# A change to a kernel

A Trainium2 kernel in raw Bass. Each change is traced through the code before it is run; then its result is given, and at the end why.

## The inputs

The reference program's inputs, by name, type and shape:

~~~text
x: float32 [6250, 256]
src: int32 [200000]
dst: int32 [200000]
L0_gnn_w1: float32 [256, 256]
L0_gnn_b1: float32 [256]
L0_gnn_g1: float32 [256]
L0_gnn_bt1: float32 [256]
L0_gnn_wg: float32 [512, 512]
L0_gnn_bg: float32 [512]
L0_gnn_gg: float32 [512]
L0_gnn_btg: float32 [512]
L0_gnn_w2: float32 [256, 512]
L0_gnn_b2: float32 [256]
L0_gnn_g2: float32 [256]
L0_gnn_bt2: float32 [256]
L0_ffn_Wr: float32 [256, 8]
L0_ffn_br: float32 [8]
L0_ffn_W1: float32 [8, 256, 256]
L0_ffn_b1: float32 [8, 256]
L0_ffn_g1: float32 [8, 256]
L0_ffn_be1: float32 [8, 256]
L0_ffn_m1: float32 [8, 256]
L0_ffn_v1: float32 [8, 256]
L0_ffn_W2: float32 [8, 256, 256]
L0_ffn_b2: float32 [8, 256]
L0_ffn_g2: float32 [8, 256]
L0_ffn_be2: float32 [8, 256]
L0_ffn_m2: float32 [8, 256]
L0_ffn_v2: float32 [8, 256]
L0_ffn_Wo: float32 [8, 256, 256]
L0_ffn_bo: float32 [8, 256]
~~~

## The kernel

This version passes the check below. Parts that the changes do not touch are left out, as marked.

~~~python
from contextlib import ExitStack
import numpy as np
import concourse.bass as bass
from concourse import mybir
F32 = mybir.dt.float32
F32R = mybir.dt.float32r
BF16 = mybir.dt.bfloat16
I32 = mybir.dt.int32
ALU = mybir.AluOpType
ACT = mybir.ActivationFunctionType
AXX = mybir.AxisListType.X
P = 128
N = 6250
C = 256
KC = C // P
E = 200000
NE = 8
NT = -(-N // P)
TPC = 7
NCH = NT // TPC
CW = TPC * P
NP = NT * P
TAIL = N - (NT - 1) * P
CUT = 512
PIECES = ((0, CUT), (CUT, CW - CUT))
LASTP = ((0, CUT), (CUT, CW - CUT - (NP - N)))
HW = CW // 2
NG = 7
GS = (8, 8, 6, 6, 6, 6, 6)
GO = tuple(sum(GS[:g]) for g in range(NG + 1))
STEPS = GO[NG]
ROUNDS = 34
WIN = ROUNDS * STEPS
NPE = 4
PSLOT = STEPS - NPE
PG = ROUNDS - 2
# ... lines 37 to 42 stand in the diff
IDB = 6
GM = 4
LASTW = E - (P - 1) * WIN
Q = WIN // 4
FIRSTG, BLOCKG = 3 * NG, 4
LOOKS = BLOCKG * NT
EARLY = 2 * NE + 5
NZ = 6
QUARTER = (0, 1, 3, 4)
PIECEW = 256
EPS = 1e-5
BN_EPS = 0.001
NEG = -1.0e37
# ... lines 56 to 60 left out
STEPN = NE * (NT // TPC)
assert NCH * TPC == NT and WIN * P >= E and (P - 1) * WIN < E and 4 * Q == WIN and PG * NPE == P and SLOTS * NG == NT
assert all(n % 2 == 0 for n in GS) and PSLOT % 2 == 0
assert BLOCKG == 4 and FIRSTG + LOOKS == NG * (PK - 1) and PK % 2 == 0 and PK >= 2 * NE
class Plan:
# ... lines 66 to 69 left out
    def region(self, *names_sizes):
        at, out = self.base, {}
        for name, size in names_sizes:
            out[name] = at
            at += -(-size // 64) * 64
            assert at <= self.top, (name, at, self.top)
        return out, at
    def at(self, name, shape, dtype, offset):
        return self.nc.alloc_sbuf_tensor_at(name, shape, dtype, offset=offset)
def build(nc, io):
    ctx = ExitStack()
    with ctx:
        plan = Plan(nc)
# ... lines 83 to 88 left out
        runs = nc.dram_tensor("runs", (N + P * WIN, C), F32, kind="Internal").ap()
        wsp = nc.dram_tensor("wsp", (NE, P, 2 * EW), F32, kind="Internal").ap()
        srcT_d = nc.dram_tensor("srcT_d", (PG, NPE * P), F32, kind="Internal").ap()
        MAT = KC * NP * 4
        small = [("ident", P * 4), ("vecs", 2048), ("stats", 4 * 2 * NCH * 6 * 4), ("fine", 2048),
                 ("pos", NT * 4)]
        common, free0 = plan.region(*small)
# ... lines 96 to 99 left out
        pos_i = plan.at("pos_i", [P, NT], I32, common["pos"])
        def sub(base, *names_sizes):
            at, out = base, {}
            for name, size in names_sizes:
                out[name] = at
                at += -(-size // 64) * 64
                assert at <= plan.top, (name, at, plan.top)
            return out
# ... lines 108 to 123 left out
        assert n <= 512
# ... lines 125 to 127 left out
        def bdv(name, j):
            a, k = der[name]
            return vecs[:, bass.ds(j + a, 1)]
        ps = ctx.enter_context(nc.psum_tensor("ps", [P, 8, 512], F32))
# ... lines 132 to 155 left out
        def windows(eng, tile, dram, s):
            full = dram[0:(P - 1) * WIN].rearrange("(p w) -> p w", w=WIN)
            eng.dma_start(tile[0:112, :], full[0:112, :]).then_inc(s, 16)
            eng.dma_start(tile[112:P - 1, :], full[112:P - 1, :]).then_inc(s, 16)
            eng.dma_start(tile[P - 1:P, 0:LASTW], dram[(P - 1) * WIN:E].rearrange("(a w) -> a w", a=1)).then_inc(s, 16)
        def tile_of(arr, c, t):
            return arr[:, bass.ds(c * TPC + t, 1), :].rearrange("p a n -> p (a n)")
        def layer_stats(dve, arr, c, s_done):
            for t in range(TPC):
                dve.bn_stats(st1[:, t, :], tile_of(arr, c, t))
            dve.drain()
            for t in range(TPC):
                dve.bn_aggr(mv1[:, t, :], st1[:, t, :])
            dve.drain()
            dve.sem_inc(s_done, 1)
        def layer_apply(act, out, arr, c):
# ... lines 172 to 178 stand in the diff
        zf = plan.at("zf", [P, NCH, 2, TPC, C], F32, places["gT"])
        ring = plan.at("ring", [P, STEPS, C], F32, places["zT"])
        src_i = plan.at("src_i", [P, WIN], I32, places["src"])
        pen = plan.at("pen", [P, WIN], F32, places["pen"])
        assert GM * CW == 2 * TPC * C and STEPS * C * 4 <= MAT == NT * C * 4
        def z_hi(c):
            return zhl[:, c, 0, :, :]
        def z_lo(c):
            return zhl[:, c, 1, :, :]
        def z_all(c):
            return zf[:, c, 1, :, :]
        def high_place(c):
            return places["gT"] + c * GM * CW * 4
        x_all = plan.at("x_all", [P, NT, C], F32, places["zT"])
        h0c = plan.at("h0c", [P, TPC, C], F32, high_place(0))
        h0h = [plan.at(f"h0h{j}", [P, KC, CW], F32R, high_place(2 + j)) for j in range(2)]
        h0l = [plan.at(f"h0l{j}", [P, KC, CW], F32R, high_place(4 + j)) for j in range(2)]
        def h0_of(c):
            return h0c[:] if c == 0 else x_all[:, c * TPC:(c + 1) * TPC, :]
        w1r = plan.at("w1r", [P, KC, C], F32, high_place(6))
# ... lines 199 to 205 stand in the diff
        junk = plan.at("junk", [P, Q], BF16, p2["junk"])
        dig = plan.at("dig", [P, WIN], I32, places["acc"])
        sel = plan.at("sel", [P, 2, P], BF16, p2["sel"])
        iof = plan.at("iof", [P, P], F32, p2["iof"])
        w_from = plan.at("w_from", [P, NT], F32, p2["from"])
        w_upto = plan.at("w_upto", [P, NT], F32, p2["upto"])
        next_i = plan.at("next_i", [P, 1], I32, p2["next"])
        iota = plan.at("iota_i", [P, P], I32, places["part_hi"])
# ... lines 214 to 221 stand in the diff
        dst_i = plan.at("dst_i", [P, WIN], I32, places["oh"])
        assert WIN * 4 <= SLOTS * NPE * P * 4 and WIN * 4 <= KC * NPE * P * 4 + PW * 4
        rowg = plan.at("rowg", [P, C], F32, high_place(6) + 3 * KC * C * 4)
        b1r = plan.at("b1r", [P, C], F32, places["oh"] + 6272)
        b1h = plan.at("b1h", [P, C], F32R, places["oh"] + 6272 + C * 4)
        bb = plan.at("bb", [P, C], F32R, places["oh"] + 6272 + 2 * C * 4)
        one2 = plan.at("one2", [P, P], F32R, places["oh"] + 6272 + 3 * C * 4)
        assert 6272 >= WIN * 4 and 6272 + 3 * C * 4 + P * 4 <= SLOTS * NPE * P * 4
        first_len = fine[:, 500:501]
        dst0 = fine[:, 501:502]
        dstz = fine[:, 502:503]
        dstn = fine[:, 503:504]
# ... lines 234 to 248 left out
        def bn_moments(dve, blocks, s_var):
# ... lines 250 to 252 left out
            dve.sem_inc(s_var, 1)
# ... lines 254 to 268 left out
        def rows(dram, c, last):
            return dram[bass.ds(c * CW, CW), :].rearrange("(t p) n -> p t n", p=P)
        with nc.Block() as block:
            @block.sync
            def _(sp):
                sp.dma_start(w1r[:], io["w1T"]).then_inc(s_w1, 16)
                sp.dma_start(rowg[:], io["rows"][0:1, :].rearrange("a n -> (a n)").partition_broadcast(P)).then_inc(s_rg, 16)
                sp.dma_start(x_all[:, 0:TPC, :], rows(io["x"], 0, False)).then_inc(s_x[0], 16)
                sp.dma_start(b1r[:], io["rows"][1:2, :].rearrange("a n -> (a n)").partition_broadcast(P)).then_inc(s_rb, 16)
                sp.dma_start(vecs[:, 0:nvec], io["vecs"]).then_inc(s_vec, 16)
                for c in range(1, NCH - 1):
                    sp.dma_start(x_all[:, c * TPC:(c + 1) * TPC, :], rows(io["x"], c, False)).then_inc(s_x[c], 16)
                a = (NCH - 1) * CW
                sp.wait_ge(s_zero, 1)
                sp.dma_start(x_all[:, NT - TPC:NT - 1, :],
                             io["x"][a:a + (TPC - 1) * P, :].rearrange("(t p) n -> p t n", p=P)).then_inc(s_x[NCH - 1], 16)
                sp.dma_start(x_all[0:TAIL, NT - 1, :], io["x"][N - TAIL:N, :]).then_inc(s_x[NCH - 1], 16)
# ... lines 286 to 299 left out
            def _(pool):
# ... lines 301 to 308 left out
                windows(pool, dst_i, io["dst"], s_dst)
                with nc.allow_non_contiguous_dma(reason="127 single elements, once"):
                    pool.dma_start(next_i[0:P - 1, :], bass.AP(io["dst"].tensor, WIN, [[WIN, P - 1], [1, 1]])).then_inc(s_dst, 16)
                windows(pool, src_i, io["src"], s_src)
                pool.memset(ones[:], 1.0).then_inc(s_idn, 1)
                pool.memset(zr[:], 0.0)
                pool.iota(iota[:], pattern=[[1, P]], base=0, channel_multiplier=0)
                pool.iota(node_i[:], pattern=[[P, NT]], base=0, channel_multiplier=1)
# ... lines 317 to 353 left out
            def _(dve):
                dve.memset(x_all[96:P, NT - 1, :], 0.0).then_inc(s_zero, 1)
# ... lines 356 to 361 left out
                def norm(c):
# ... lines 363 to 368 left out
                    dve.sem_inc(s_rs, 1)
# ... lines 370 to 372 left out
                def penalties():
                    dve.wait_ge(s_dst, 64)
                    dve.tensor_tensor(pen[:, 1:WIN], dst_i[:, 1:WIN], dst_i[:, 0:WIN - 1], ALU.not_equal)
                    dve.memset(pen[:, 0:1], 1.0)
                    dve.tensor_copy(dst0, dst_i[:, 0:1])
                    dve.drain()
                    dve.tensor_scalar(pen[:], pen[:], NEG, None, ALU.mult)
# ... lines 380 to 388 left out
                def table(t, mask):
                    dve.tensor_scalar(dig[:], dst_i[:], mask, None, ALU.bitwise_and)
                    dve.drain()
                    dve.tensor_copy(t[:, :, 0:Q], dig[:].rearrange("p (b n) -> p b n", n=Q))
# ... lines 393 to 401 left out
                dve.sem_inc(s_w1s, 1)
# ... lines 403 to 443 left out
            def _(pe):
# ... lines 445 to 453 left out
                def mm(c):
                    pe.wait_ge(s_lo, c + 1)
                    if c:
                        pe.wait_ge(s_z, c)
                    for t in range(TPC):
                        o, cols = banks(4, 4)[:, t * C:(t + 1) * C], slice(t * P, (t + 1) * P)
                        pe.matmul(o, one2[:], bb[:], start=True, stop=False)
                        r = three(pe, o, [((h0h[c % 2][:, k, cols], h0l[c % 2][:, k, cols]), (w1h[:, k, :], w1l[:, k, :])) for k in range(KC)],
                                  False, True)
                    r.then_inc(s_Z, 1)
                turn(0)
                turn(1)
                pe.wait_ge(s_wl, 1)
                pe.wait_ge(s_bb, 1)
                for c in range(NCH):
# ... lines 469 to 475 stand in the diff
        assert places["part_hi"] == places["part"] + PW * 4 and 2 * PW * 4 >= 3 * 512 * 4
        assert places["zT"] + STEPS * C * 4 + 512 * 4 + PIECEW * 4 <= places["gT"]
        wah = plan.at("wah", [P, KC, 512], F32R, places["part"])
        wa_at = (places["zT"] + STEPS * C * 4, places["part"] + KC * 512 * 4)
        war = [plan.at(f"war{k}", [P, 512], F32, at) for k, at in enumerate(wa_at)]
        wal = [plan.at(f"wal{k}", [P, 512], F32R, at) for k, at in enumerate(wa_at)]
        wbq = plan.at("wbq", [P, PIECEW], F32, places["zT"] + STEPS * C * 4 + 512 * 4)
        part_hi = plan.at("part_hi", [P, PW], F32R, places["part_hi"])
        srcTs = plan.at("srcTs", [P, P], F32, places["part"])
        ahead = plan.at("ahead", [P, P], F32, p2["ids"])
        wrap = plan.at("wrap", [P, P], F32, p2["ids"] + P * 4)
        accT = plan.at("accT", [P, KC, NPE * P], F32, places["acc"])
        zs_at = (places["oh"], p2["tab"], places["oh"] + 2 * KC * CUT * 4)
        assert zs_at[2] + 2 * KC * CUT * 4 <= places["part"] and zs_at[1] + 2 * KC * CUT * 4 <= p2["ids"]
        zs = [plan.at(f"zs{j}", [P, 2, KC, CUT], F32R, at) for j, at in enumerate(zs_at)]
        w = sub(places["oh"], ("tailT", KC * P * 4), ("scan", KC * P * 4), ("fix", C * 4), ("rowx", 3 * P * 4))
# ... lines 492 to 495 left out
        fixi = plan.at("fixi", [P, 1], I32, p2["fixi"])
        s_g = [sem(f"s_g{k}") for k in range(NG)]
        s_st = [sem(f"s_st{k}") for k in range(NG)]
        s_ids, s_ch, s_cp, s_from, s_sel, s_win, s_half, s_count, s_sums, s_prev, s_ends = (sem("s_" + k) for k in "ids ch cp from sel win half count sums prev ends".split())
        s_accS, s_back = sem("s_accS"), sem("s_back")
        s_ohd, s_oha, s_ohf, s_ab, s_pe, s_acc0, s_idp = sem("s_ohd"), sem("s_oha"), sem("s_ohf"), sem("s_ab"), sem("s_pe"), sem("s_acc0"), sem("s_idp")
        s_tt, s_tst, s_tev, s_zh, s_zl, s_srcf, s_srcT, s_srcS, s_srcD = sem("s_tt"), sem("s_tst"), sem("s_tev"), sem("s_zh"), sem("s_zl"), sem("s_srcf"), sem("s_srcT"), sem("s_srcS"), sem("s_srcD")
        s_row, s_c4, s_c5, s_c6, s_c7, s_p2d = (sem(f"s_c{k}_") for k in range(6))
        s_wa, s_wbq, s_wd, s_bgx, s_wah, s_wal, s_A, s_aev = (sem("s2_" + k) for k in "wa wbq wd bgx wah wal A aev".split())
        s_fsd = sem("s_fsd")
        s_part, s_xh, s_xl, s_xs = sem("s_part"), sem("s_xhi"), sem("s_xlo"), sem("s_xst")
        NPIECE = 2 * NCH
        ND, NA = NG * len(BD), NG * len(BA)
        def run_rows(step, n):
            return runs[N:, :].rearrange("(p w) n -> p (w n)", w=WIN)[:, bass.ds(step * C, n * C)]
        def rounds(body):
            for i in range(ROUNDS):
                body(i, i % 2, (i // 2, i % 2) if i < 2 * NE else None)
        def piece_of(n):
            a, w = PIECES[n % 2]
            return n // 2, a, w
        def turned(n, k):
# ... lines 518 to 523 stand in the diff
            return PSLOT // 2 * (i - 1) + p
        def gathered(i, g):
            return 16 * sum(by_pool(j, g) for j in range(i + 1))
        with nc.Block() as block:
            @block.gpsimd
            def _(pool):
                for i in range(ROUNDS):
                    for g in range(NG):
                        if i:
                            pool.wait_ge(s_st[g], 16 * i)
                        for k in range(GO[g], GO[g] + by_pool(i, g)):
                            if i and (k - GO[g]) % 4 == 0:
                                pool.wait_ge(s_ch, STEPS * i + k - LEAD)
                            pool.indirect_dma_start(ring[:, k, :], None, runs[0:N, :],
                                                    bass.IndirectOffsetOnAxis(ap=src_i[:, STEPS * i + k:STEPS * i + k + 1], axis=0)
                                                    ).then_inc(s_g[g], 16)
            @block.scalar
            def _(act):
                def picks_out(i):
                    two = (4, 2)[i % 2]
                    act.wait_ge(s_acc0, i + 1)
                    act.activation(accT[:].rearrange("p k n -> p (k n)"), banks(two, 2), ACT.Copy).then_inc(s_accS, 1)
                def result(i):
                    two = (4, 2)[(i - 1) % 2]
                    act.wait_ge(s_st[NG - 1], 16 * i)
                    act.wait_ge(s_ch, STEPS * i + 1)
                    act.wait_ge(s_back, i)
# ... lines 551 to 561 stand in the diff
                        return
                    J = pair(i, k // 2)
                    if k in GO:
                        act.wait_ge(s_g[GO.index(k)], gathered(i, GO.index(k)))
                    if J >= 2:
                        i0, p0 = divmod(J - 2, PSLOT // 2)
                        act.wait_ge(s_ch, STEPS * (i0 + 1) + 2 * p0 + 2)
                    act.activation(ps[:, RAWB[J % 2], :], ring[:, k:k + 2, :].rearrange("p s n -> p (s n)"), ACT.Copy).then_inc(s_cp, 1)
                def high(i):
                    wait(act, s_part, 16 * i + 16)
                    act.activation(part_hi[:], part[:], ACT.Copy).then_inc(s_xh, 1)
                def late_high():
                    act.wait_ge(s_wd, 4)
# ... lines 575 to 577 left out
                def hots(i, h, g):
                    raws = range(GO[g], GO[g + 1], 2)
                    (a, b), (c,) = BA
# ... lines 581 to 590 left out
                def numbers(i, h):
                    wait(act, s_ids, 16 * i + 16)
                    act.activation(ps[:, IDB, :], ids[:, bass.ds(h, 1), :].rearrange("p a n -> p (a n)"), ACT.Copy).then_inc(s_idp, 1)
                def body(i, h, piece):
# ... lines 595 to 603 left out
                    if i == EARLY + 5:
# ... lines 605 to 612 left out
                for c in range(NCH):
                    act.activation(z_hi(c), z_all(c), ACT.Copy).then_inc(s_zh, 1)
# ... lines 615 to 618 left out
                for i in range(PK):
# ... lines 620 to 626 left out
                def sums(n, m):
                    c, a, w = piece_of(n)
                    act.wait_ge(s_A, GM * n + m + 1)
                    act.activation(gT[:, c, m, a:a + w], ps[:, 4 + m, 0:w], ACT.Identity, bias=dv("bgx", m)).then_inc(s_aev, 1)
                picks_out(PK - 1)
                result(PK)
                act.wait_ge(s_count, NT)
# ... lines 634 to 643 left out
            def _(sp):
# ... lines 645 to 647 left out
                def columns(i, h):
                    sp.dma_start(ids[:, bass.ds(h, 1), :].rearrange("p a n -> p (a n)"),
                                 srcT_d[bass.ds(i, 1), :].rearrange("a n -> (a n)").partition_broadcast(P)).then_inc(s_ids, 16)
                def store(i, g):
                    wait(sp, s_ch, STEPS * i + GO[g + 1])
                    sp.dma_start(run_rows(STEPS * i + GO[g], GS[g]),
                                 ring[:, GO[g]:GO[g + 1], :].rearrange("p s n -> p (s n)")).then_inc(s_st[g], 16)
                def fetch(i, q, h):
                    if i:
                        wait(sp, s_xs, 32 * i)
                    sp.dma_start(part[:], io["Wx"][q, :, h * PW:(h + 1) * PW]).then_inc(s_part, 16)
                def keep(i, q, h):
                    wait(sp, s_xl, i + 1)
                    for a, t in ((0, part_hi[:].bitcast(F32)), (1, part[:])):
                        sp.dma_start(wsp[q, :, a * EW + h * PW:a * EW + (h + 1) * PW], t).then_inc(s_xs, 16)
                def subtrahend(j):
# ... lines 664 to 669 stand in the diff
                        wait(sp, s_ids, 16 * i + 16)
                        if not first:
                            wait(sp, s_oha, NA * i)
                        columns(i + 1, 1 - h)
                    if piece is not None:
                        fetch(i, *piece)
                    for g in range(NG):
                        store(i, g)
                        if g == 4 and piece is not None:
                            keep(i, *piece)
                        if g == 4 and i == EARLY:
                            sp.wait_ge(s_xs, 32 * 2 * NE)
                            for k in range(KC):
# ... lines 683 to 692 stand in the diff
            @block.vector
            def _(dve):
                def chain(i, k):
                    banked = by_bank(i, k)
                    row = ring[:, k, :]
                    if banked:
                        J = pair(i, k // 2)
                        row = ps[:, RAWB[J % 2], k % 2 * C:(k % 2 + 1) * C]
                        if k % 2 == 0:
                            dve.wait_ge(s_cp, J + 1)
                    elif k in GO:
                        dve.wait_ge(s_g[GO.index(k)], gathered(i, GO.index(k)))
                    if k == PSLOT and 1 <= i <= PK:
                        dve.wait_ge(s_pe, i)
                    if STEPS * i + k:
                        dve.wait_ge(s_ch, STEPS * i + k)
                    before = k - 1 if k else (0 if i == 0 else STEPS - 1)
                    dve.scalar_tensor_tensor(out=ring[:, k, :], in0=ring[:, before, :],
                                             scalar=pen[:, STEPS * i + k:STEPS * i + k + 1], in1=row,
# ... lines 712 to 718 stand in the diff
                def choose_upto(t):
                    dve.wait_ge(s_from, t + 1)
                    dve.scalar_tensor_tensor(out=sel[:, t % 2, :], in0=iof[:], scalar=w_upto[:, t:t + 1], in1=sel[:, t % 2, :],
                                             op0=ALU.is_lt, op1=ALU.mult).then_inc(s_sel, 1)
                def count(n):
                    t, b = divmod(n, BLOCKG)
                    dve.wait_ge(s_win, n + 1)
                    r = dve.tensor_scalar(junk[:], ps[:, 0, 0:Q], nodef[:, t:t + 1], None, ALU.is_le, ALU.add,
                                          accum_out=cnt[:, QUARTER[b], t:t + 1])
                    if b < BLOCKG - 1:
                        r.then_inc(s_half, 1)
                    else:
                        dve.tensor_copy(cnt[:, 2, t:t + 1], ps[:, 0, Q:Q + 1]).then_inc(s_count, 1)
                def late_bias():
                    dve.wait_ge(s_win, NG * (EARLY + 1) - FIRSTG)
                    dve.tensor_tensor(dv("bgx"), vec("bg"), ps[:, 0, 448:448 + GM], ALU.add).then_inc(s_bgx, 1)
                def late_weight(j):
                    dve.wait_ge(s_wbq, 16 * j + 16)
                    piece = war[j // 2][:, j % 2 * PIECEW:(j % 2 + 1) * PIECEW]
                    dve.tensor_tensor(piece, piece, wbq[:], ALU.subtract).then_inc(s_wd, 1)
# ... lines 739 to 748 left out
                def row_low(c):
                    dve.wait_ge(s_zh, c + 1)
                    dve.tensor_tensor(z_lo(c), z_all(c), z_hi(c).bitcast(F32), ALU.subtract).then_inc(s_zl, 1)
# ... lines 752 to 769 left out
                below, upper, window, before, has, node = (cnt[:, j, :] for j in range(6))
                def edge_sums():
# ... lines 772 to 776 left out
                    dve.tensor_scalar(window, window, float(WIN), None, ALU.mult)
                    dve.tensor_copy(node, nodef[:])
# ... lines 779 to 786 left out
                    dve.tensor_copy(before[:, 1:NT], window[:, 0:NT - 1]).then_inc(s_sums, 1)
                def ends():
                    dve.wait_ge(s_prev, 1)
                    dve.tensor_tensor(has, window, ps[:, 0, 0:NT], ALU.subtract).then_inc(s_ends, 1)
                    dve.scalar_tensor_tensor(out=below, in0=window, scalar=float(N - 1), in1=node, op0=ALU.add, op1=ALU.subtract)
# ... lines 792 to 794 left out
                    dve.tensor_tensor(below, below, node, ALU.add)
                    dve.drain()
                    dve.tensor_copy(pos_i[:], below)
                def first_ends():
                    dve.wait_ge(s_row, 32)
                    dve.tensor_copy(rowf[0:1, 0:P - 1], rowi[0:1, 0:P - 1])
                    dve.tensor_copy(rowf[0:1, P:2 * P - 1], rowi[0:1, P:2 * P - 1])
                    dve.memset(rowf[0:1, P - 1:P], 0.0)
                    dve.memset(rowf[0:1, 2 * P - 1:2 * P], 0.0)
                    dve.tensor_scalar(has[:, 0:1], node[:, 0:1], float(WIN), float(N - 1), ALU.mult, ALU.add)
# ... lines 805 to 809 left out
                    dve.sem_inc(s_c4, 1)
                def body(i, h, piece):
                    if i < PK:
                        wait(dve, s_idp, i + 1)
                    for g in range(NG):
# ... lines 815 to 819 left out
                        for j in range(3):
                            chain(i, k + j)
                            if i < PK:
                                one_hot(i, h, g, BD[j])
                        chain(i, k + 3)
                        if i == EARLY + 1 and g == 1:
# ... lines 826 to 828 left out
                        if at == 0 and 0 <= t < NT:
                            choose_from(t)
                        if i < PK:
                            one_hot(i, h, g, BD[3])
                        chain(i, k + 4)
                        if at == 0 and 0 <= t < NT:
                            choose_upto(t)
                        for k in range(GO[g] + 5, GO[g + 1]):
                            chain(i, k)
                        if i == 0 and g == 1:
                            expert_vectors()
                        if i == 0 and g == 0:
                            bn_affine(dve, KC, dv("tmp")[:, 0:2], vec("bt1"), dv("a1"), dv("c1"), s_bsd, 1)
                        if g == 3 and piece is not None:
                            low(i)
                        if i == PK - 1 and g == 1:
                            edge_sums()
                        if i == PK and g == 1:
                            ends()
                        if i == PK and g == 4:
                            first_ends()
                        if EARLY + 1 <= i <= EARLY + 4 and g == 3:
                            late_weight(i - EARLY - 1)
                        if i == EARLY + 6 and g == 3:
                            late_low()
                dve.tensor_copy(srcf[:].rearrange("p (g s) -> p g s", s=NPE),
                                src_i[:, STEPS:STEPS * (PG + 1)].rearrange("p (g s) -> p g s", s=STEPS)[:, :, PSLOT:STEPS]).then_inc(s_srcf, 1)
                dve.tensor_copy(nodef[:], node_i[:])
                dve.tensor_copy(iof[:], iota[:])
                dve.tensor_scalar(nodeneg[:], node_i[:], -1.0, None, ALU.mult)
                dve.drain()
                dve.tensor_scalar(w_from[:], nodef[:], -1.0, nodef[:, 0:1], ALU.mult, ALU.add)
                dve.tensor_copy(tabl[:, :, Q:Q + 1], nodef[:, 0:1].unsqueeze(1).to_broadcast([P, 4, 1]))
                dve.memset(tabh[:, :, Q:Q + 1], 0.0)
                dve.drain()
                dve.tensor_scalar(w_upto[:], w_from[:], dstn, None, ALU.add)
# ... lines 865 to 867 left out
                dve.sem_inc(s_bnd, 1)
# ... lines 869 to 874 left out
            def _(pe):
                def look(q):
                    n = q - FIRSTG - 1
                    if 0 <= n < LOOKS:
# ... lines 879 to 884 left out
                        if q == NG * (EARLY + 1):
                            late_shift()
                        pe.matmul(ps[:, 0, 0:Q + 1], sel[:, t % 2, :], tabh[:, b, :], start=True, stop=False)
                        pe.matmul(ps[:, 0, 0:Q + 1], sel[:, t % 2, :], tabl[:, b, :], start=False, stop=True).then_inc(s_win, 1)
# ... lines 889 to 893 left out
                def edges_before():
                    pe.wait_ge(s_sums, 1)
                    pe.matmul(ps[:, 0, 0:NT], ahead[:], cnt[:, 2, :], start=True, stop=False)
                    pe.matmul(ps[:, 0, 0:NT], wrap[:], cnt[:, 3, :], start=False, stop=True).then_inc(s_prev, 1)
                def turn_back(i):
                    two = (4, 2)[i % 2]
                    pe.wait_ge(s_accS, i + 1)
                    for b in range(NPE):
                        for k in range(KC):
                            r = pe.transpose(ps[:, two + b // 2, b % 2 * C + k * P:b % 2 * C + (k + 1) * P],
                                             accT[:, k, b * P:(b + 1) * P], ident[:])
                    r.then_inc(s_back, 1)
                def picked(i):
                    two = (4, 2)[i % 2]
                    if i >= 2:
                        wait(pe, s_pe, i - 1)
                    for g in range(0, NG):
                        if i == 0:
                            wait(pe, s_zl, g + 1)
                        for v in range(SLOTS):
                            if v == 5:
                                look(NG * i + g)
                            if v in BD:
                                wait(pe, s_ohd, ND * i + len(BD) * g + BD.index(v) + 1)
                            else:
# ... lines 919 to 927 stand in the diff
                            turn_back(i - 1)
                        if i == PK - 1 and g == 4:
                            edges_before()
                    for k in range(KC):
                        r = pe.matmul(ps[:, two + k, 0:2], zr[:], zr[:, 0:2], start=False, stop=True, skip_group_check=True)
# ... lines 933 to 939 stand in the diff
                            u = 4 * c + 2 * m + j
                            if u >= NZ:
                                pe.wait_ge(s_tst, u - NZ + 1)
                            for t in range(w // P):
                                r = pe.transpose(ps[:, u % NZ, t * P:(t + 1) * P],
                                                 z_all(c)[:, a // P + t, m * P:(m + 1) * P], ident[:])
                            r.then_inc(s_tt, 1)
                for i in range(PK):
                    picked(i)
                turn_back(PK - 1)
                def columns(n, k):
                    c, a, w = piece_of(n)
                    if n == 1 and k == 0:
                        pe.wait_ge(s_pe, PK)
# ... lines 954 to 957 left out
                    for b, part_of in enumerate((z_hi(c), z_lo(c))):
# ... lines 959 to 962 left out
                def sums(n, m):
# ... lines 964 to 968 left out
                    cols = slice(m * P, (m + 1) * P)
                    three(pe, ps[:, 4 + m, 0:w],
                          [((wah[:, k, cols], wal[k][:, cols]), (zs[n % 3][:, 0, k, 0:w], zs[n % 3][:, 1, k, 0:w])) for k in range(KC)],
                          True, True).then_inc(s_A, 1)
                pe.wait_ge(s_ch, STEPS * (PK - 1))
# ... lines 974 to 986 left out
                pe.matmul(ps[:, 0, 256:256 + 2 * P], ones[0:1, :], rowf[0:1, :], start=True, stop=True)
        s_fg, s_fx = sem("s_fg"), sem("s_fx")
        with nc.Block() as block:
# ... lines 990 to 1015 left out
            def _(pe):
                for k in range(KC):
                    r = pe.transpose(ps[:, 4, k * P:(k + 1) * P], ring[:, STEPS - 1, k * P:(k + 1) * P], ident[:])
# ... lines 1019 to 1024 left out
            def _(pool):
                pool.indirect_dma_start(fix[:], None, runs, bass.IndirectOffsetOnAxis(ap=fixi[:], axis=0)).then_inc(s_fg, 16)
                pool.wait_ge(s_p2d, 1)
                pool.indirect_dma_start(runs, bass.IndirectOffsetOnAxis(ap=fixi[:], axis=0), fix[:], None).then_inc(s_fx, 16)
                pool.wait_ge(s_fx, 16)
        q = sub(places["ring"], ("w2h", 4 * C * 4), ("w2l", 4 * C * 4), ("wbh", KC * 512 * 4), ("wbl", KC * 512 * 4),
# ... lines 1031 to 1033 left out
        gm = plan.at("gm", [P, NT, C], F32, places["zT"])
# ... lines 1035 to 1043 left out
        with nc.Block() as block:
            @block.sync
            def _(sp):
                sp.dma_start(wbr[:], io["wgT"][:, KC:2 * KC, :]).then_inc(s_wb, 16)
                sp.dma_start(w2r[:], io["w2T"]).then_inc(s_w2, 16)
# ... lines 1049 to 1051 left out
            def _(pool):
                for c in range(NCH):
                    if c >= 2:
                        pool.wait_ge(s_T3, 2 * (c - 1))
                    for t in range(TPC):
                        if c:
                            pool.wait_ge(s_gm[t], 16 * c)
                        pool.indirect_dma_start(gm[:, c * TPC + t, :], None, runs,
                                                bass.IndirectOffsetOnAxis(ap=pos_i[:, c * TPC + t:c * TPC + t + 1], axis=0)).then_inc(s_gm[t], 16)
# ... lines 1061 to 1075 left out
            def _(dve):
                dve.sem_inc(s_gev, 2)
# ... lines 1078 to 1088 left out
                def g_out(c, m):
                    dve.wait_ge(s_G, 2 * (GM * c + m) + 2)
                    gs = gT[:, c, m, :]
                    dve.tensor_tensor(gs, banks(4 + 2 * (m % 2), 2)[:, 0:CW], gs, ALU.add).then_inc(s_gev, 1)
                def stats(c, m):
                    for b, (a, w) in enumerate(PIECES):
                        dve.bn_stats(bnst[:, m, 2 * c + b, :], gT[:, c, m, a:a + w])
                def finish(c, m):
                    for b, (a, w) in enumerate(PIECES):
                        dve.wait_ge(s_G, 2 * (GM * c + m) + b + 1)
                        gs = gT[:, c, m, a:a + w]
# ... lines 1100 to 1103 left out
                        dve.bn_stats(bnst[:, m, 2 * c + b, :], gT[:, c, m, a:a + LASTP[b][1]])
# ... lines 1105 to 1126 left out
                dve.sem_inc(s_bnv, 1)
                bn_affine(dve, GM, vec("gg"), vec("btg"), dv("ag"), dv("cg"), s_bsd, 2)
            @block.tensor
            def _(pe):
# ... lines 1131 to 1137 left out
                def sums(c, m):
                    pe.wait_ge(s_gev, GM * c + m + 1)
                    cols = slice(m * P, (m + 1) * P)
                    for b, (a, w) in enumerate(PIECES):
                        if m == 0:
                            pe.wait_ge(s_ml, 2 * c + b + 1)
                        three(pe, ps[:, 4 + 2 * (m % 2) + b, 0:w],
                              [((wbh[:, k, cols], wbl[:, k, cols]), (mh[:, c % 2, k, a:a + w], ml[:, c % 2, k, a:a + w])) for k in range(KC)],
# ... lines 1146 to 1155 left out
        q = sub(free0, ("oT", MAT), ("gT", 2 * MAT), ("w2h", 4 * C * 4), ("w2l", 4 * C * 4),
                ("u", 2 * 4 * HW * 4), ("uh", 2 * 4 * HW * 4), ("ul", 2 * 4 * HW * 4))
        assert q["gT"] == places["gT"]
        oT = plan.at("oT", [P, KC, NP], F32, q["oT"])
        assert q["w2h"] == places["ring"]
# ... lines 1161 to 1166 left out
        fw = plan.at("fw", [P, 3, 2, 3, KC, C], F32R, free0 + MAT)
        y = plan.at("y", [P, 3, TPC, C], F32, free0 + MAT + 3 * 2 * EW * 4)
# ... lines 1169 to 1174 left out
        assert MAT % 64 == 0 and 3 * 2 * EW * 4 % 64 == 0 and 3 * 2 * EW * 4 + TPC * C * 4 <= 4 * GM * CW * 4
        with nc.Block() as block:
# ... lines 1177 to 1186 left out
            def _(act):
                def gelu(n, k):
                    c, j = n // 2, n % 2
                    return act.activation(u[:, j, k, :], gT[:, c, k, j * HW:(j + 1) * HW], ACT.Gelu_apprx_tanh,
# ... lines 1191 to 1209 left out
            def _(dve):
                dve.sem_inc(s_ul, 2)
                dve.sem_inc(s_oev, 2)
# ... lines 1213 to 1239 left out
                dve.sem_inc(s_ul, 1)
# ... lines 1241 to 1246 left out
                dve.sem_inc(s_bnv, 1)
                bn_affine(dve, KC, vec("g2"), vec("bt2"), dv("a2"), dv("c2"), s_bsd, 3)
            @block.tensor
            def _(pe):
                pe.sem_inc(s_O, 2)
                for k in range(GM):
                    pe.wait_ge(s_ulk, k + 1)
                    for m in range(KC):
                        cols = slice(m * P, (m + 1) * P)
                        r = three(pe, ps[:, m, 0:HW], [((w2h[:, k, cols], w2l[:, k, cols]), (uh[:, 0, k, :], ul[:, 0, k, :]))],
                                  k == 0, k == GM - 1)
                r.then_inc(s_O, 1)
                for n in range(1, NH):
# ... lines 1260 to 1262 left out
                    for m in range(KC):
                        cols = slice(m * P, (m + 1) * P)
                        r = three(pe, ps[:, 2 * j + m, 0:HW],
                                  [((w2h[:, k, cols], w2l[:, k, cols]), (uh[:, j, k, :], ul[:, j, k, :])) for k in range(GM)], True, True)
# ... lines 1267 to 1271 left out
        q = sub(free0, ("oT", MAT), ("fw", 3 * 2 * EW * 4), ("y", 3 * TPC * C * 4), ("v", KC * CW * 4), ("hn", TPC * C * 4),
# ... lines 1273 to 1275 left out
        assert q["fw"] == free0 + MAT and q["y"] == q["fw"] + 3 * 2 * EW * 4
# ... lines 1277 to 1293 left out
        s_wr, s_z, s_v, s_V, s_x1, s_mv2, s_sd2, s_hn, s_N, s_nh, s_nl, s_L, s_lg, s_LT, s_lc, s_sub, s_exp, s_w = (
            sem("s5_" + k) for k in "wr z v V x1 mv2 sd2 hn N nh nl L lg LT lc sub exp w".split())
# ... lines 1296 to 1309 left out
        with nc.Block() as block:
            @block.sync
            def _(sp):
                sp.dma_start(wr[:], io["Wr"]).then_inc(s_wr, 16)
                sp.wait_ge(s_z, 1)
                sp.dma_start(br[0:NE, :], io["br"]).then_inc(s_wr, 16)
                sp.dma_start(bo[:].rearrange("p e n -> p (e n)"), io["bo"].rearrange("e n -> (e n)").partition_broadcast(P)).then_inc(s_bo, 16)
                residual(sp, 1)
                residual(sp, 2)
                for n in range(STEPN):
                    c, e = divmod(n, NE)
                    if c < LAST and e == NE - 1:
                        sp.wait_ge(s_acc, TPC * (n + 1))
                        sp.dma_start(rows(io["out"], c, False), y[:, c % 3, :, :]).then_inc(s_out[c % 3], 16)
# ... lines 1324 to 1331 left out
                sp.dma_start(io["out"][a:a + 4 * P, :].rearrange("(t p) n -> p t n", p=P), y[:, LAST % 3, 0:4, :]).then_inc(s_outx, 16)
                sp.wait_ge(s_acc, TPC * STEPN)
                sp.dma_start(io["out"][a + 4 * P:a + (TPC - 1) * P, :].rearrange("(t p) n -> p t n", p=P),
                             y[:, LAST % 3, 4:TPC - 1, :]).then_inc(s_outx, 16)
                sp.dma_start(io["out"][N - TAIL:N, :], y[0:TAIL, LAST % 3, TPC - 1, :]).then_inc(s_outx, 16)
# ... lines 1337 to 1340 left out
            def _(pool):
                pool.memset(br[:], 0.0).then_inc(s_z, 1)
                for c in range(1, NCH):
                    pool.wait_ge(s_res[c % 3], 16 * (c // 3 + 1))
                    if c < NCH - 1:
                        pool.dma_start(y[:, c % 3, :, :], rows(io["x"], c, False), accum_op=ALU.add).then_inc(s_rx[c % 3], 16)
                    else:
                        a = c * CW
                        pool.dma_start(y[:, c % 3, 0:TPC - 1, :], io["x"][a:a + (TPC - 1) * P, :].rearrange("(t p) n -> p t n", p=P),
                                       accum_op=ALU.add).then_inc(s_rx[c % 3], 16)
                        pool.dma_start(y[0:TAIL, c % 3, TPC - 1, :], io["x"][N - TAIL:N, :], accum_op=ALU.add).then_inc(s_rx[c % 3], 16)
# ... lines 1352 to 1427 left out
            def _(dve):
# ... lines 1429 to 1445 left out
                def first_aggr(h):
# ... lines 1447 to 1449 left out
                    dve.sem_inc(s_mv2, 1)
# ... lines 1451 to 1460 left out
                def first_lo(h):
                    t0, t1 = BHALF[h]
                    at = slice(t0 * P, t1 * P)
# ... lines 1464 to 1466 left out
                def measure(c):
# ... lines 1468 to 1474 left out
                    dve.sem_inc(s_mv2, 1)
# ... lines 1476 to 1482 left out
                def norm_lo(c, h):
                    t0, t1 = BHALF[h]
                    at = slice(t0 * P, t1 * P)
# ... lines 1486 to 1583 left out
            def _(pe):
# ... lines 1585 to 1621 left out
                def first_L1():
                    pe.wait_ge(s_fw[0], 16)
                    for b, (a, w) in enumerate(PIECES):
                        pe.wait_ge(s_nl, b + 1)
                        for m in range(KC):
                            cols = slice(m * P, (m + 1) * P)
                            r = three(pe, ps[:, 2 * m + b, 0:w],
                                      [((fw[:, 0, 0, 0, k, cols], fw[:, 0, 1, 0, k, cols]), (hnh[:, 0, k, a:a + w], hnl[:, 0, k, a:a + w]))
# ... lines 1630 to 1632 left out
                def logits(c):
# ... lines 1634 to 1636 left out
                    for b, (a, w) in enumerate(PIECES):
                        at = slice(a, a + w)
# ... lines 1639 to 1647 left out
                def layer(n, j, m, src_h, src_l):
                    cols = slice(m * P, (m + 1) * P)
                    for b, (a, w) in enumerate(PIECES):
                        r = three(pe, ps[:, 2 * m + b, 0:w],
                                  [((fw[:, n % 3, 0, j, k, cols], fw[:, n % 3, 1, j, k, cols]), (src_h[:, k, a:a + w], src_l[:, k, a:a + w]))
# ... lines 1653 to 1666 left out
                def L3(n):
                    pe.wait_ge(s_hl6, 4 * n + 4)
                    b = n % 3
                    for i, (t0, t1) in enumerate(PAIRS):
# ... lines 1671 to 1674 left out
                        for t in range(t0, t1):
                            st = slice(t * P, (t + 1) * P)
# ... lines 1677 to 1709 left out
def kernel(**inputs):
    from concourse import bacc
    from concourse.bass_utils import run_bass_kernel_spmd as run
    a = {k: np.ascontiguousarray(v) for k, v in inputs.items()}
    def cols(v):
        return np.ascontiguousarray(np.reshape(v, (-1, P)).T)
    def blocks(w):
        return np.ascontiguousarray(w.reshape(w.shape[0] // P, P, w.shape[1]).transpose(1, 0, 2))
    g, f = "L0_gnn_", "L0_ffn_"
    named = {"b1": a[g + "b1"], "g1": a[g + "g1"], "bt1": a[g + "bt1"], "bg": a[g + "bg"], "gg": a[g + "gg"], "btg": a[g + "btg"],
             "b2": a[g + "b2"], "g2": a[g + "g2"], "bt2": a[g + "bt2"],
             "fb1": a[f + "b1"], "fg1": a[f + "g1"], "fbe1": a[f + "be1"], "fm1": a[f + "m1"], "v1": a[f + "v1"],
             "fb2": a[f + "b2"], "fg2": a[f + "g2"], "fbe2": a[f + "be2"], "fm2": a[f + "m2"], "v2": a[f + "v2"]}
    data = {
        "x": a["x"], "src": a["src"], "dst": a["dst"],
        "vecs": np.concatenate([cols(named[n]) for n, _ in VECS], axis=1),
        "rows": np.stack([named["g1"].reshape(-1), named["b1"].reshape(-1)]),
        "w1T": blocks(a[g + "w1"].T), "wgT": blocks(a[g + "wg"].T), "w2T": blocks(a[g + "w2"].T),
# ... lines 1728 to 1734 stand in the diff
    r = run(nc, [{"in_" + k: v for k, v in data.items()}], core_ids=[0])
    return r.results[0]["out"]
~~~

## The check

Each version is built for the chip and then run in the instruction-level simulator with its race detector on. The run must end, and the outputs must be finite and agree with the reference within bounds. A version can fail by a data race, a semaphore race, a deadlock, NaN or inf, wrong values, a read of memory that it has not written, or a refusal by the build. The simulator fills memory that was never written with NaN and refuses most reads of bytes that still belong to an earlier tile.

## Change 1, to the kernel above

~~~diff
--- before.py
+++ after.py
@@ -37,6 +37,8 @@
 PK = PG
 SLOTS = 7
 LEAD = 21
+HOTS = 2 * SLOTS
+DESCS = 4096
 BD = (1, 3, 4, 6)
 BA = ((0, 2), (5,))
 RAWB = (1, 7)
@@ -172,7 +174,7 @@
             for t in range(TPC):
                 r = act.activation(out[:, t, :], tile_of(arr, c, t), ACT.Identity, bias=nm1[:, t:t + 1], scale=rs1[:, t:t + 1])
             return r
-        places = sub(free0, ("zT", MAT), ("gT", 2 * MAT), ("ring", 0), ("src", WIN * 4), ("pen", WIN * 4), ("oh", SLOTS * NPE * P * 4),
+        places = sub(free0, ("zT", MAT), ("gT", 2 * MAT), ("ring", 0), ("src", WIN * 4), ("pen", WIN * 4), ("oh", HOTS * NPE * P * 4),
                      ("acc", KC * NPE * P * 4), ("part", PW * 4), ("part_hi", PW * 4), ("free", 0))
         gT = plan.at("gT", [P, NCH, GM, CW], F32, places["gT"])
         zhl = plan.at("zhl", [P, NCH, 2, TPC, C], F32R, places["gT"])
@@ -199,7 +201,7 @@
         w1h = plan.at("w1h", [P, KC, C], F32R, high_place(6) + KC * C * 4)
         w1l = plan.at("w1l", [P, KC, C], F32R, high_place(6) + 2 * KC * C * 4)
         p2 = sub(places["free"], ("tab", 4 * (Q + 1) * 4), ("junk", 2 * Q * 2), ("sel", P * 4), ("ids", 2 * NPE * P * 4),
-                 ("cnt", 6 * NT * 4), ("zr", P * 2), ("rowi", 2 * P * 4), ("rowf", 2 * P * 4), ("node", NT * 4), ("nodef", NT * 4),
+                 ("cnt", 6 * NT * 4), ("zr", P * 2), ("node", NT * 4), ("nodef", NT * 4),
                  ("nodeneg", NT * 4), ("from", NT * 4), ("upto", NT * 4), ("next", 64), ("fixi", 64), ("iof", P * 4), ("ones", P * 4))
         tabh = plan.at("tabh", [P, 4, Q + 1], BF16, p2["tab"])
         tabl = plan.at("tabl", [P, 4, Q + 1], BF16, p2["tab"] + 8 * (Q + 1))
@@ -214,8 +216,9 @@
         ones = plan.at("ones", [P, P], F32, p2["ones"])
         cnt = plan.at("cnt", [P, 6, NT], F32, p2["cnt"])
         zr = plan.at("zr", [P, P], BF16, p2["zr"])
-        rowi = plan.at("rowi", [1, 2 * P], I32, p2["rowi"])
-        rowf = plan.at("rowf", [1, 2 * P], F32, p2["rowf"])
+        rowi = plan.at("rowi", [1, 2 * P], I32, places["zT"] + STEPS * C * 4 + 512 * 4)
+        rowf = plan.at("rowf", [1, 2 * P], F32, p2["junk"])
+        assert 2 * P <= PIECEW and 2 * P * 4 <= 2 * Q * 2
         node_i = plan.at("node_i", [P, NT], I32, p2["node"])
         nodef = plan.at("nodef", [P, NT], F32, p2["nodef"])
         nodeneg = plan.at("nodeneg", [P, NT], F32, p2["nodeneg"])
@@ -469,7 +472,7 @@
                     mm(c)
                     if c + 2 < NCH:
                         turn(c + 2)
-        oh = plan.at("oh", [P, SLOTS, NPE * P], F32R, places["oh"])
+        oh = plan.at("oh", [P, HOTS, NPE * P], F32R, places["oh"])
         ids = plan.at("ids", [P, 2, NPE * P], F32, p2["ids"])
         srcf = plan.at("srcf", [P, PG * NPE], F32, places["part_hi"] + P * 4)
         part = plan.at("part", [P, PW], F32, places["part"])
@@ -518,6 +521,8 @@
             return (4, 6)[k] if n == 0 else (2, 0)[k]
         def by_pool(i, g):
             return GS[g] - (NPE if g == NG - 1 and 1 <= i <= PK else 0)
+        def hot(i, g, v):
+            return SLOTS * ((i + g) % 2) + v
         def by_bank(i, k):
             return 1 <= i < PK - 1 and k < PSLOT
         def pair(i, p):
@@ -551,11 +556,11 @@
                     act.activation(ring[:, PSLOT:STEPS, :].rearrange("p s n -> p (s n)"), banks(two, 2), ACT.Copy).then_inc(s_pe, 1)
                 def distance(i, h, g, v):
                     wait(act, s_ohf, NT * i + SLOTS * g + v + 1)
-                    return act.activation(oh[:, v, :], ids[:, bass.ds(h, 1), :].rearrange("p a n -> p (a n)"), ACT.Abs,
+                    return act.activation(oh[:, hot(i, g, v), :], ids[:, bass.ds(h, 1), :].rearrange("p a n -> p (a n)"), ACT.Abs,
                                           bias=nodeneg[:, bass.ds(SLOTS * g + v, 1)])
                 def one_hots(i, g, j):
                     wait(act, s_ab, NA * i + len(BA) * g + j + 1)
-                    slots = slice(BA[j][0], BA[j][-1] + 1, max(1, BA[j][-1] - BA[j][0]))
+                    slots = slice(hot(i, g, BA[j][0]), hot(i, g, BA[j][-1]) + 1, max(1, BA[j][-1] - BA[j][0]))
                     act.activation(oh[:, slots, :], oh[:, slots, :].bitcast(F32), ACT.Relu, bias=ones[:, 0:1], scale=-1.0).then_inc(s_oha, 1)
                 def raw(i, k):
                     if not by_bank(i, k) or k >= GO[NG]:
@@ -664,6 +669,11 @@
                     if j:
                         sp.wait_ge(s_wd, j)
                     sp.dma_start(wbq[:], io["wgT"][:, KC + j // 2, j % 2 * PIECEW:(j % 2 + 1) * PIECEW]).then_inc(s_wbq, 16)
+                def borders():
+                    sp.wait_ge(s_wd, 4)
+                    with nc.allow_non_contiguous_dma(reason="127 single elements, once"):
+                        sp.dma_start(rowi[0:1, 0:P - 1], bass.AP(io["dst"].tensor, WIN - 1, [[0, 1], [WIN, P - 1]])).then_inc(s_row, 16)
+                        sp.dma_start(rowi[0:1, P:2 * P - 1], bass.AP(io["dst"].tensor, WIN, [[0, 1], [WIN, P - 1]])).then_inc(s_row, 16)
                 def body(i, h, piece):
                     first = isinstance(i, int) and i == 0
                     if i < PK - 1:
@@ -683,10 +693,9 @@
                                 sp.dma_start(war[k][:], io["wgT"][:, k, :]).then_inc(s_wa, 16)
                         if g == 4 and EARLY <= i < EARLY + 4:
                             subtrahend(i - EARLY)
+                        if g == 4 and i == EARLY + 8:
+                            borders()
                 columns(0, 0)
-                with nc.allow_non_contiguous_dma(reason="127 single elements, once"):
-                    sp.dma_start(rowi[0:1, 0:P - 1], bass.AP(io["dst"].tensor, WIN - 1, [[0, 1], [WIN, P - 1]])).then_inc(s_row, 16)
-                    sp.dma_start(rowi[0:1, P:2 * P - 1], bass.AP(io["dst"].tensor, WIN, [[0, 1], [WIN, P - 1]])).then_inc(s_row, 16)
                 rounds(body)
                 for g in range(NG):
                     sp.wait_ge(s_st[g], 16 * ROUNDS)
@@ -712,7 +721,7 @@
                                              op0=ALU.add, op1=ALU.max).then_inc(s_ch, 1)
                 def one_hot(i, h, g, v):
                     wait(dve, s_ohf, NT * i + SLOTS * g + v + 1)
-                    dve.tensor_scalar(oh[:, v, :], ps[:, IDB, :],
+                    dve.tensor_scalar(oh[:, hot(i, g, v), :], ps[:, IDB, :],
                                       nodef[:, SLOTS * g + v:SLOTS * g + v + 1], None, ALU.is_equal).then_inc(s_ohd, 1)
                 def choose_from(t):
                     dve.tensor_scalar(sel[:, t % 2, :], iof[:], w_from[:, t:t + 1], None, ALU.is_ge).then_inc(s_from, 1)
@@ -919,9 +928,9 @@
                                 wait(pe, s_oha, NA * i + len(BA) * g + (1 if v in BA[0] else 2))
                             for k in range(KC):
                                 cols = slice(k * P, (k + 1) * P)
-                                pe.matmul(ps[:, two + k, :], z_hi(g)[:, v, cols], oh[:, v, :], start=g == 0 and v == 0, stop=False,
+                                pe.matmul(ps[:, two + k, :], z_hi(g)[:, v, cols], oh[:, hot(i, g, v), :], start=g == 0 and v == 0, stop=False,
                                           skip_group_check=True)
-                                r = pe.matmul(ps[:, two + k, :], z_lo(g)[:, v, cols], oh[:, v, :], start=False,
+                                r = pe.matmul(ps[:, two + k, :], z_lo(g)[:, v, cols], oh[:, hot(i, g, v), :], start=False,
                                               stop=False, skip_group_check=True)
                             r.then_inc(s_ohf, 1)
                         if g == 1 and i:
@@ -933,7 +942,7 @@
                     r.then_inc(s_acc0, 1)
                 pe.wait_ge(s_srcf, 1)
                 pe.transpose(ps[:, 6, 0:P], srcf[:], ident[:]).then_inc(s_srcT, 1)
-                pe.sem_inc(s_ohf, SLOTS)
+                pe.sem_inc(s_ohf, HOTS)
                 for c in range(NCH):
                     for m in range(KC):
                         for j, (a, w) in enumerate(PIECES):
@@ -1728,7 +1737,7 @@
         "Wr": blocks(a[f + "Wr"]), "br": a[f + "br"].reshape(NE, 1), "bo": a[f + "bo"],
         "Wx": np.stack([np.concatenate([blocks(a[f + k][e]).reshape(P, KC * C) for k in ("W1", "W2", "Wo")], axis=1) for e in range(NE)]),
     }
-    nc = bacc.Bacc("TRN2", target_bir_lowering=False, num_devices=1)
+    nc = bacc.Bacc("TRN2", target_bir_lowering=False, num_devices=1, dynamic_dma_scratch_size=DESCS)
     io = {k: nc.dram_tensor("in_" + k, v.shape, I32 if v.dtype.kind == "i" else F32, kind="ExternalInput").ap() for k, v in data.items()}
     io["out"] = nc.dram_tensor("out", (N, C), F32, kind="ExternalOutput").ap()
     build(nc, io)
~~~

### Trace

1. The hunks, in order.
 - New constants are `HOTS = 14` and `DESCS = 4096`.
 - `places["oh"]` grows from SLOTS to HOTS rows.
 - `rowi` and `rowf` leave the `p2` list. `rowi` goes to `zT + STEPS*C*4 + 2048`, `rowf` to `p2["junk"]`, with a size assert.
 - `oh` becomes `[P, HOTS, 512]`, and `hot(i, g, v)` indexes it in `distance`, `one_hots`, `one_hot` and the matmuls of `picked`.
 - The two border DMAs move from the SP prologue to `borders()` in round EARLY+8, behind `s_wd >= 4`.
 - PE's initial credit on `s_ohf` becomes 14.
 - The DMA scratch size becomes 4096.

2. Space. STEPS = 8+8+5·6 = 46, WIN = 34·46 = 1564, Q = 391. `oh` was 7·4·128·4 = 14336 bytes and is now 28672, so +14336. Dropping `rowi` and `rowf` gives −2048. The scratch goes from the 16 KiB that the Trainium skill's SBUF page states to 4096, −12288. The sum is exactly 0. The definition of `plan.top` is left out. If it follows the scratch size, the old fit carries over.

3. Does `hot` return the slot whose old reader was awaited? Let n = 49i + 7g + v. Because 7 is odd, (i+g)%2 equals (7i+g)%2, so hot = n mod 14.
 - First: n=0 waits `s_ohf >= 1`, met by the credit of 14. n=13 waits 14, also met.
 - Then n=14 (i=0, g=2, v=0, slot 0) waits 15, so PE finished n=0, the slot's previous user.
 - Round border: i=1, g=0, v=0 has n=49, slot 7, previous user n=35 (g=5, v=0, slot 7). The wait is 50 = 14+36, so n=35 is done.
 - Last: i=31, g=6, v=6 gives n=1567, slot 13, wait 1568 = 14+1554, so n=1553 is done.
 The reuse is ordered, and the sole increments come from PE.

4. The strided slice of `one_hots`: for BA[0]=(0,2) at parity 1 it is slice(7,10,2), slots 7 and 9. For (5,) it is slice(12,13,1). Both are inside 14, and the views are legal ScalarE operands. The matmul reads the same `hot`.

5. Does the greater run-ahead endanger `ids` or bank 6? `columns(i+1, 1-h)` waits `s_oha >= NA*i`, so every Relu of earlier rounds, and each Abs before it, is complete. `numbers` rewrites bank 6 after DVE's reads of the earlier round. The old 7-credit wait reached only index 49(i−1)+40 before round i−1's last ACT one-hot, never DVE's index 48, so the order cannot have rested on the credit. Its line is in the omitted body.

6. `rowi` in its new place. It sits on `wbq`, 1024 bytes, ending at 47104+2048+1024 = 50176 = MAT, exactly at `gT`. `late_weight(3)` runs in round EARLY+4 = 25 and gives `s_wd` 4. `borders` issues in round 29 after that wait, and no fifth `subtrahend` follows. `first_ends` waits `s_row` 32, both DMAs' full counts, in round 32. The ring ends at 47104 and war[0] at 49152. This move closes.

7. `rowf` in its new place. Old users of these bytes are `junk`, written by `count` on DVE. The looks end at FIRSTG+LOOKS = 21+196 = 217 = 7·31, before round PK = 32, and `count` is on the same DVE. Against `junk`, the reuse is ordered, since DVE's own waits on `s_ch` in `chain` stand between. Who else owns these bytes?

8. `zs_at = (places["oh"], p2["tab"], places["oh"] + ...)`. zs[1] starts at `tab` and is 2·2·512·4 = 8192 bytes. `tab` takes 4·392·4 = 6272, so `junk` starts at tab+6272, and `rowf` is tab+6272 to tab+7296 on partition 0. That lies inside zs[1], half b=1, k=1, whose bytes are 6144 to 8192: columns 32 to 287. The old `rowf` stood after `ids`, and the assert `zs_at[1] + 2 * KC * CUT * 4 <= p2["ids"]` kept zs[1] clear of it. The new assert checks size only.

9. Are the lives disjoint? `rowf` is written by DVE in `first_ends`, at i=32, g=4. It is read by `pe.matmul(ps[:, 0, 256:256 + 2 * P], ones[0:1, :], rowf[0:1, :], ...)`, the last PE instruction of that block, after the column and sum loops. zs[n % 3] with n = 1, 4, 7, 10, 13 is zs[1]. Its widths are 384 for odd n and 512 for even n, so every one of these pieces covers columns 32 to 287.
 - Piece 1 cannot start before PE passes `s_pe >= PK`, given by `result(PK)`, which needs only `s_ch >= 46·32+1`, the first chain of round 32, and the store wait.
 - DVE's `rowf` write comes in group 4 of that round, k from 28 onward.
 - ACT's `act.wait_ge(s_count, NT)` stands before its late section and protects `tab` and `junk` from the earlier use. It says nothing about `first_ends`.

10. Could a later wait order them? PE's printed wait is `s_ch >= STEPS*(PK-1)`, a whole round before `first_ends`. An `s_c4` wait before the final matmul orders the DVE write with PE's read, not with the filling of zs[1]. The filling lines are among the omitted ones. Even if the filler were ordered after `first_ends`, pieces 1 to 13 would overwrite `rowf` before the final matmul reads it. Ordering `first_ends` after piece 13 would need DVE to stop in round 32 for all pieces, and no printed line does so. The overlap is a fault either way: unordered accesses first, spoiled borders otherwise.

11. The smaller scratch affects Pool DMAs. Each gather has 128 rows, and the accumulating loads 7·128 = 896. The Trainium skill warns of descriptor overflow in a carveout of 16 KiB per partition but does not give the limit at 4 KiB. A 16-partition ring of 4096 bytes each has room for about 4096 descriptors of 16 bytes in all, above 896 if they spread over the engines. This leaves a small risk.

12. Weighing. The doubled one-hot buffer, the credit and `rowi` hold. `rowf` now shares bytes with zs[1] while both are live, with DVE's write in round 32 and the zs fills from the same round on different engines' schedules. A race is the expected first report. Wrong values are second, if omitted waits happen to order the fills. A build refusal or DMA trouble from the scratch size is less likely.

Verdict before the run: it fails with a data race (chance of passing: 9 in 100).

### Result

The version read memory that it had not written, or went out of bounds.

~~~text
RuntimeError: Attempt to read data for sbuf tensor zs1_1069 (id: 66) accessed memory that's potentially conflicting with
  - rowf_83 (line 80, 
~~~

## Trying a fix

Steps 8 and 9 found this fault: the read of `zs1_1069` (id 66) meets bytes owned by `rowf_83`, with "line 80" in that owner's entry, cut there. `rowf` needs 1024 bytes live through the final matmul; `rowi`'s bytes serve, converted in place, adding no space.

~~~diff
--- before.py
+++ after.py
@@ -218,6 +218,6 @@
         zr = plan.at("zr", [P, P], BF16, p2["zr"])
         rowi = plan.at("rowi", [1, 2 * P], I32, places["zT"] + STEPS * C * 4 + 512 * 4)
-        rowf = plan.at("rowf", [1, 2 * P], F32, p2["junk"])
-        assert 2 * P <= PIECEW and 2 * P * 4 <= 2 * Q * 2
+        rowf = plan.at("rowf", [1, 2 * P], F32, places["zT"] + STEPS * C * 4 + 512 * 4)
+        assert 2 * P <= PIECEW
         node_i = plan.at("node_i", [P, NT], I32, p2["node"])
         nodef = plan.at("nodef", [P, NT], F32, p2["nodef"])
~~~

Bytes 49152 to 50176 after `zT` lie past `war[0]` and below `gT`, and `wbq` is finished there. Each copy reads and writes the same elements after `s_row` reaches 32, and the memsets fill only elements 127 and 255; `z_lo` over `z_all` is already such an in-place pair. A left-out late reader of `rowi` would break it, and the 4096-byte scratch is untested in the later accumulating loads. Both risks look smaller than the chance of passing. Chance of passing: 86 in 100.

The patched version passed the check.

The run confirms that `rowf` on the bytes of `rowi` passes, with the doubled `oh` and the 4096 scratch kept; the patched version was not run on a chip. The patch cures the overlap and adds no wait. It gives up `rowi` as a separate buffer: its values are gone once `first_ends` converts them. That no left-out line needs them later was a guess at the time. The passing run fits it but tests no hunk alone.

## Why change 1 failed

The deciding rule is the check's own: it refuses most reads, as one tile's, of bytes that still belong to another tile. Before the change, `rowf` stood after `ids`, and the assert ending in `<= p2["ids"]` kept `zs[1]` below both. The reader was likely a matmul of PE's `sums`, after a fill and then the write in `first_ends`.

A chip would very likely be harmed too. The loop over the pieces is left out, but the last PE matmul, which reads `rowf`, appears to stand after it. Unless `first_ends` came after the last read of `zs[1]`, which no printed wait ensures, either the borders or a sum's operand is spoiled. This was not run.

The trace in hindsight. Steps 8 and 9 found the exact overlap. Step 12 went wrong in naming its class: "A race is the expected first report. Wrong values are second". It never weighed the check's stated refusal of a read of bytes belonging to another tile. Step 10 weighed fills landing after `first_ends`, and `first_ends` coming after piece 13. It did not follow the order between them: a fill, then the `rowf` write, then PE's read of `zs[n % 3]`.

Step 9 says that `result(PK)` needs only the `s_ch` wait and the store wait, but the printed `act.wait_ge(s_back, i)` stands there too; that wait does not order `first_ends`, so the conclusion is unchanged. Step 5 states that `numbers` rewrites bank 6 after DVE's reads, yet its only printed wait is on `s_ids`, so that order was asserted rather than shown. The patched version keeps that code, and the scratch size that step 11 called a small risk, and it passed the check. The counts of `hot` and of `rowi` hold.

To carry over. When a small buffer is moved onto a supposedly dead one, compare its byte range with every allocation placed by base address over that region, and with the asserts that kept the old place clear. If two names are live on the same bytes, weigh the refused foreign read beside the race.
